# A change to a kernel

A Trainium2 kernel in raw Bass. Each change is traced through the code before it is run; then its result is given, and at the end why.

## The inputs

From the reference program:

~~~python
kernel_name = 'mk_perceiver_d2_seqx_r8_c82c2b'
~~~

The reference program's inputs, by name, type and shape:

~~~text
x: float32 [128, 32, 128]
ctx_768: float32 [128, 257, 96]
L0_xattn_Wq: float32 [128, 1024]
L0_xattn_Wk: float32 [96, 1024]
L0_xattn_Wv: float32 [96, 1024]
L0_xattn_Wo: float32 [1024, 128]
L0_xattn_bo: float32 [128]
L0_attn_Wq: float32 [128, 16, 64]
L0_attn_Wk: float32 [128, 16, 64]
L0_attn_Wv: float32 [128, 16, 64]
L0_attn_Wo: float32 [16, 64, 128]
L0_attn_proj: float32 [64, 64]
L0_attn_W1: float32 [128, 512]
L0_attn_b1: float32 [512]
L0_attn_W2: float32 [512, 128]
L0_attn_b2: float32 [128]
L0_attn_ln1_g: float32 [128]
L0_attn_ln1_b: float32 [128]
L0_attn_ln2_g: float32 [128]
L0_attn_ln2_b: float32 [128]
L0_ffn_gate_w: float32 [8, 128]
L0_ffn_w1: float32 [8, 128, 128]
L0_ffn_b1: float32 [8, 128]
L0_ffn_w2: float32 [8, 128, 128]
L0_ffn_b2: float32 [8, 128]
L0_ffn_w3: float32 [8, 128, 128]
L0_ffn_b3: float32 [8, 128]
L0_ffn_sw1: float32 [256, 128]
L0_ffn_sw2: float32 [256, 128]
L0_ffn_sw3: float32 [128, 256]
L1_xattn_q_w: float32 [128, 128]
L1_xattn_q_b: float32 [128]
L1_xattn_kv_w: float32 [96, 256]
L1_xattn_kv_b: float32 [256]
L1_xattn_proj_w: float32 [128, 128]
L1_xattn_proj_b: float32 [128]
L1_attn_Wq: float32 [128, 128]
L1_attn_Wk: float32 [128, 128]
L1_attn_Wv: float32 [128, 128]
L1_attn_Wo: float32 [128, 128]
L1_attn_bo: float32 [128]
L1_ffn_gate_w: float32 [32, 128]
L1_ffn_expert_gate: float32 [32, 64, 128]
L1_ffn_expert_up: float32 [32, 64, 128]
L1_ffn_expert_down: float32 [32, 128, 64]
L1_ffn_shared_gate_w: float32 [64, 128]
L1_ffn_shared_up_w: float32 [64, 128]
L1_ffn_shared_down_w: float32 [128, 64]
~~~

## The kernel

This version passes the check below. Parts that the changes do not touch are left out, as marked.

~~~python
from contextlib import ExitStack
import numpy as np
import concourse.bass as bass
from concourse import mybir
F32 = mybir.dt.float32
F32R = mybir.dt.float32r
ACT = mybir.ActivationFunctionType
ALU = mybir.AluOpType
AX = mybir.AxisListType
B, N, D = 128, 32, 128
P = 128
T = B * N // P
SEQ = P // N
C, CA = 96, 97
NK = 257
H = 16
# ... lines 17 to 23 left out
FF = 512
E0, E1 = 8, 32
# ... lines 26 to 39 left out
        self.ident = sb("ident", [P, P])
        self.sems = []
        self.ps = ctx.enter_context(nc.psum_tensor("ps", [P, 8, 512], F32))
    def sem(self, name):
        self.sems.append(self.nc.alloc_semaphore(name))
        return self.sems[-1]
# ... lines 46 to 70 left out
def split(nc, dve, hi, lo, src, count, n):
    nc.vector.tensor_copy(hi, src).then_inc(count, 1)
    dve.wait_ge(count, n + 1)
    return nc.vector.tensor_tensor(lo, src, hi.bitcast(F32), ALU.subtract)
# ... lines 75 to 78 left out
def stage_xattn(nc, k, w, ctx_q, ctx_k, ctx_l, last_mask, scratch, next_loads, x_dram, ident):
    name = "l0"
    with ExitStack() as ctx:
        sb = lambda n, s: ctx.enter_context(nc.sbuf_tensor(f"{name}_{n}", s, F32))
        sem = lambda n: k.sem(f"{name}_{n}")
        ps = k.ps
# ... lines 85 to 114 left out
        S_B, W_B = 0, 4
        Q_B, Y_B, X_B = S_B, W_B, W_B + 1
# ... lines 117 to 124 left out
        out_mm, x_ok, last_ok = sem("out_mm"), sem("x_ok"), sem("last_ok")
        m_in, cleared, w_out, lw_in = sem("m_in"), sem("cleared"), sem("w_out"), sem("lw_in")
        counted, next_in, lp_ok, lp_set, lt_ok = sem("counted"), sem("next_in"), sem("lp_ok"), sem("lp_set"), sem("lt_ok")
# ... lines 128 to 140 left out
        def _(sp):
# ... lines 142 to 179 left out
            early_tiles, few = 8, -(-len(next_loads) // 6)
# ... lines 181 to 429 left out
        def _(act):
# ... lines 431 to 470 left out
            for n in range(NQ):
                for par in range(2):
                    for g in range(2):
                        made_a = ps[:, 2 * par + g, :].rearrange("p (r c n) -> p c r n", r=2, c=2)
                        to = A2[:, n, par:HG:2, 2 * N * g:2 * N * g + 2 * N].rearrange("p c (r m) -> p c r m", r=2)
# ... lines 476 to 515 left out
def heads_weights(nc, ctx, w, ctx_t, ctx_l, last_mask):
    sizes = {"ka": [CA, D], "va": [CA, D], "wq": [P, D], "wo": [P, D], "hm4": [P, HG], "head_mask": [P, H], "qb": [P, 1]}
    sb = lambda n, size: ctx.enter_context(nc.sbuf_tensor(f"l1_{n}", size, F32))
    bufs = {n: sb(n, size) for n, size in sizes.items()}
    bufs["ctxl"], bufs["last_m"], bufs["ctxT"] = sb("ctxl", [CA, B]), sb("last_m", [P, SEQ]), sb("ctxT", [CA, 3, SEQ * NK])
    loads = [(bufs[n], w[n]) for n in sizes] + [(bufs["ctxl"], ctx_l), (bufs["last_m"], last_mask)]
# ... lines 522 to 524 left out
def stage_heads(nc, k, w, bufs, ctx_t, scratch, next_loads):
    name = "l1"
    with ExitStack() as ctx:
        sb = lambda n, s: ctx.enter_context(nc.sbuf_tensor(f"{name}_{n}", s, F32))
        sem = lambda n: k.sem(f"{name}_{n}")
        ps = k.ps
# ... lines 531 to 551 left out
        S_B, T_B, KV_B, O_B = 0, 4, 6, 7
        X_AT, Q_AT, OUT_AT = 0, P, 2 * P
# ... lines 554 to 558 left out
        lt_ok, last_ok, out_mm, x_ok = sem("lt_ok"), sem("last_ok"), sem("out_mm"), sem("x_ok")
        cleared, lp_set, w_out, lw_in, next_in = sem("cleared"), sem("lp_set"), sem("w_out"), sem("lw_in"), sem("next_in")
# ... lines 561 to 839 left out
        def _(pool):
            def last_keys(t, j):
                nc.gpsimd.tensor_copy(kv[:, j, :, K_W:NK], klast[:, bass.ds(SEQ * t, SEQ)][:, :, None]).then_inc(kl_ok, 1)
            def spread(t, j):
                pool.wait_ge(q_sb, t + 1)
                shape = [P, SEQ, HG, N]
# ... lines 846 to 875 left out
def performer_weights(nc, ctx, w):
    sizes = {"wqT": [P, H // 2, D], "wkT": [P, H // 2, D], "projT": [P, DH0], "wq": [P, H * DH0], "wk": [P, H * DH0],
# ... lines 878 to 880 left out
    bufs = {n: ctx.enter_context(nc.sbuf_tensor(f"enc_{n}", size, F32)) for n, size in sizes.items()}
    return bufs, [(bufs[n], w[n]) for n in sizes]
def stage_performer(nc, k, bufs, kept):
    dn = float(DH0) ** -0.25
    with ExitStack() as ctx:
        sb = lambda n, s: ctx.enter_context(nc.sbuf_tensor(f"enc_{n}", s, F32))
        ps = k.ps
# ... lines 888 to 890 left out
        w1, w2, b1, rows = [bufs[n] for n in ("w1", "w2", "b1", "rows")]
        with ExitStack() as att:
            sb = lambda n, s: att.enter_context(nc.sbuf_tensor(f"enc_{n}", s, F32))
            sbr = lambda n, s: att.enter_context(nc.sbuf_tensor(f"enc_{n}", s, F32R))
            sem = lambda n: k.sem(f"enc_{n}")
            wo = bufs["wo"]
            wide = sbr("wide", [P, 10, H * DH0])
# ... lines 898 to 900 left out
            NG = T // 4
# ... lines 902 to 925 left out
            xf = ek[:, :].rearrange("p (j q) -> p j q", j=2)
# ... lines 927 to 929 left out
            X_B, PAIRS = 6, (0, 4, 2)
# ... lines 931 to 1089 left out
            def _(act):
# ... lines 1091 to 1140 left out
                def turned(g):
# ... lines 1142 to 1144 left out
                    nc.scalar.copy(xf[:, g % 2, :], ps[:, X_B + g % 2, :]).then_inc(xf_ok, 1)
# ... lines 1146 to 1168 left out
            def _(dve):
# ... lines 1170 to 1178 left out
                def exponent_q(t, j):
                    dve.wait_ge(cc_ok, t + 1)
                    nc.vector.tensor_tensor(heads(eq[:, j, :]), heads(both(BC)),
                                            cc[:, :, None].to_broadcast([P, H, DH0]), ALU.subtract).then_inc(sub_ok, 1)
                def exponent_k(t, j, turns):
                    dve.wait_ge(back[j], 16 * turns)
                    dve.wait_ge(dk_ok, t + 1)
                    nc.vector.tensor_tensor(heads(ek[:, :]), heads(dash[:, j, :]),
                                            dk[:, :, None].to_broadcast([P, H, DH0]), ALU.subtract).then_inc(subk_ok, 1)
# ... lines 1188 to 1222 left out
                def weights_low(n, w):
                    for par in range(2):
                        dve.wait_ge(pk_hi, 2 * n + par + 1)
                        nc.vector.scalar_tensor_tensor(wide_half(2 * w + 1, par), made_half(n, par), dn,
                                                       wide_half(2 * w, par).bitcast(F32), ALU.mult,
                                                       ALU.subtract).then_inc(pk_ok, 1)
# ... lines 1229 to 1256 left out
            def _(pool):
# ... lines 1258 to 1263 left out
                def halve(g):
# ... lines 1265 to 1268 left out
                    nc.gpsimd.tensor_tensor(group_of(1, g), x4, group_of(0, g).bitcast(F32), ALU.subtract).then_inc(xl_ok, 1)
                def halve_weights(n, w, src):
                    nc.gpsimd.tensor_copy(wide[:, 2 * w, :], src[:, :]).then_inc(halves, 1)
                    pool.wait_ge(halves, 2 * n + 1)
                    nc.gpsimd.tensor_tensor(wide[:, 2 * w + 1, :], src[:, :], wide[:, 2 * w, :].bitcast(F32),
                                            ALU.subtract).then_inc(halves, 1)
# ... lines 1275 to 1279 left out
        with ExitStack() as net:
            sb = lambda n, s: net.enter_context(nc.sbuf_tensor(f"net_{n}", s, F32))
            sem = lambda n: k.sem(f"net_{n}")
            PART = 4
            NG = T // PART
            w1g, cols = sb("w1g", [P, FF]), bufs["cols"]
# ... lines 1286 to 1293 left out
            c_ok, xb_ok, half_set, p_ok, var_ok, root_ok, f_ok, fa_ok, g_ok, x_ok = [sem(n) for n in (
                "c_ok xb_ok half_set p_ok var_ok root_ok f_ok fa_ok g_ok x_ok").split()]
            (ln, w_mm, set_ok, n_ok, tr_mm, tr_ok, up_mm, low_ok, m_ok, h_ok, y_mm, y_ok, base_ok, sum_ok) = [sem(n) for n in (
                "ln w_mm set_ok n_ok tr_mm tr_ok up_mm low_ok m_ok h_ok y_mm y_ok base_ok sum_ok").split()]
            T_B, U_B, Y_B = 0, 2, 6
# ... lines 1299 to 1304 left out
            def _(pe):
# ... lines 1306 to 1310 left out
                def up(g, j, c, reused):
                    if reused:
                        pe.wait_ge(h_ok, NF * g + c - NF + 1)
                    nc.tensor.matmul(ps[:, U_B + c, :], w1g[:, c * P:c * P + P], nT[:, j, :], start=True,
                                     stop=True).then_inc(up_mm, 1)
                def down(g, j, n):
                    if n == 0:
                        pe.wait_ge(h_ok, NF * g + NF)
# ... lines 1319 to 1355 left out
            def _(dve):
                nc.vector.memset(ones[:, :], 1.0).then_inc(set_ok, 1)
                nc.vector.tensor_scalar(w1g[:, :], w1[:, :], cols[:, 0:1], None, ALU.mult).then_inc(set_ok, 1)
                rstd_dve(nc, k, dve, ln, EPS_ENC)
                def normal(g, j):
                    for n in range(PART):
                        t = PART * g + n
                        nc.vector.tensor_scalar(n4[:, j, n, :], at(res, t), k.mean[:, bass.ds(t, 1)],
                                                k.rstd[:, bass.ds(t, 1)], ALU.subtract, ALU.mult).then_inc(n_ok, 1)
                def elu(g, j, c):
                    dve.wait_ge(m_ok, NF * g + c + 1)
                    nc.vector.scalar_tensor_tensor(hT[:, j, c, :], ps[:, U_B + c, :], up_bias[:, c:c + 1], m[:, c % 2, :],
                                                   ALU.add, ALU.max).then_inc(h_ok, 1)
# ... lines 1369 to 1398 left out
                def count_x(g):
                    dve.wait_ge(x_ok, g + 1)
# ... lines 1401 to 1423 left out
                nc.vector.tensor_tensor(b1p[:, :], ps[:, Y_B, 0:NF], b1[:, :], ALU.add).then_inc(sum_ok, 1)
# ... lines 1425 to 1428 left out
                nc.vector.tensor_tensor(row[:, :], rows[:, 1, :], ps[:, Y_B + 1, 0:D], ALU.subtract).then_inc(sum_ok, 1)
                dve.wait_ge(sum_ok, 4)
                nc.vector.tensor_tensor(row[:, :], row[:, :], rows[:, 2, :], ALU.add).then_inc(sum_ok, 1)
# ... lines 1432 to 1434 left out
            def _(act):
                rstd_act(nc, k, act, ln)
                def final(g, j):
                    act.wait_ge(f_ok, g + 1)
                    if g > 1:
                        act.wait_ge(x_ok, g - 1)
# ... lines 1441 to 1445 left out
                def turned(g, j):
                    act.wait_ge(tr_mm, g + 1)
                    nc.scalar.copy(nT[:, j, :], ps[:, T_B + j, :]).then_inc(tr_ok, 1)
# ... lines 1449 to 1454 left out
                def expo(g, c, reused):
                    act.wait_ge(low_ok, NF * g + c + 1)
                    if reused:
                        act.wait_ge(h_ok, NF * g + c - 1)
# ... lines 1459 to 1478 left out
            def _(pool):
                wide = [P, PART, D]
                def base(g, j):
# ... lines 1482 to 1487 left out
                    nc.gpsimd.tensor_tensor(r, r, row[:, None, :].to_broadcast(wide), ALU.add).then_inc(base_ok, 1)
                    nc.gpsimd.tensor_tensor(xs, xs, rows[:, 4:5, :].to_broadcast(wide), ALU.add).then_inc(xb_ok, 1)
# ... lines 1490 to 1502 left out
                def added(g, j):
                    pool.wait_ge(fa_ok, g + 1)
                    n, xs = f4[:, j, :, :], part_of(k.x, g)
                    nc.gpsimd.tensor_tensor(n, n, rows[:, 3:4, :].to_broadcast(wide), ALU.mult).then_inc(g_ok, 1)
                    pool.wait_ge(g_ok, g + 1)
                    pool.wait_ge(xb_ok, g + 1)
                    nc.gpsimd.tensor_tensor(xs, n, xs, ALU.add).then_inc(x_ok, 1)
# ... lines 1510 to 1516 left out
def ranked_mask(nc, dve, count, s, gt, eq, lower, mask, n, keep, base):
    shape = [P, T, n, n]
# ... lines 1519 to 1522 left out
    nc.vector.tensor_tensor(eq, eq, lower[:, None, :, :].to_broadcast(shape), ALU.mult).then_inc(count, 1)
# ... lines 1524 to 1530 left out
def router_logits(nc, k, ctx, name, gate, gate_in, n_experts, logits, sb, sem):
    xn, xnT = sb("xn_r", [P, 2, D]), sb("xnT_r", [P, 2, P])
    xn_ok, xt_mm, xt_sb, lg_mm = sem("xn_ok_r"), sem("xt_mm_r"), sem("xt_sb_r"), sem("lg_mm")
    ps = k.ps
    def tensor(pe):
        pe.sem_inc(xt_mm, 2)
        pe.sem_inc(lg_mm, 2)
        with pe.Fori(0, T // 2) as i:
            for j in range(2):
                pe.wait_ge(xn_ok, 2 * i + j + 1)
                nc.tensor.transpose(ps[:, j, 0:P], xn[:, j, :], k.ident[:, :]).then_inc(xt_mm, 1)
# ... lines 1542 to 1550 left out
    def scalar(act):
        with act.Fori(0, T // 2) as i:
            for j in range(2):
                act.wait_ge(xt_mm, 2 * i + j + 3)
                act.wait_ge(lg_mm, 2 * i + j + 1)
                nc.scalar.copy(xnT[:, j, :], ps[:, j, 0:P]).then_inc(xt_sb, 1)
    return tensor, vector, scalar, lg_mm
def stage_moe0(nc, k, w, next_loads, gains_d):
    ED, NG, UNITS = E0 * D, T // 4, 10
    NV, RANK_OPS = NG * UNITS, 7
    SHARED = (4, 9)
    with ExitStack() as ctx:
        sb = lambda n, s: ctx.enter_context(nc.sbuf_tensor(f"m0_{n}", s, F32))
        sbr = lambda n, s: ctx.enter_context(nc.sbuf_tensor(f"m0_{n}", s, F32R))
        sem = lambda n: k.sem(f"m0_{n}")
        ps = k.ps
        gate, lower = sb("gate", [P, E0]), sb("lower", [P, E0, E0])
# ... lines 1568 to 1570 left out
        wide = sbr("wide", [P, 4, ED])
        xn4, xf = sb("xn4", [P, 2, 4, D]), sb("xf", [P, T, P])
# ... lines 1573 to 1577 left out
        sw_wide, xg = sbr("sw_wide", [P, 2, 4 * P]), sbr("xg", [P, 2, 2, 512])
        xh_ok, xl_ok = sem("xh_ok"), sem("xl_ok")
        scaled = sb("scaled", [P, 3, 2, 512])
        hh, g3 = sb("hh", [P, 4, 512]), sb("g3", [P, 4, 512])
        yb, acc = sb("yb", [P, 3, 512]), sb("acc", [P, 2, 512])
        (g_in, w_in, ln, sh_set, xv_ok, xa_ok, xt_mm, xf_ok, lg_mm, st0, ex0_ok, st, ex_ok, rk) = [
            sem(n) for n in "g_in w_in ln sh_set xv_ok xa_ok xt_mm xf_ok lg_mm st0 ex0_ok st ex_ok rk".split()]
        wh_ok, wl_ok, ba_ok, c_mm, c_ok, ct_ready = [sem(n) for n in "wh_ok wl_ok ba_ok c_mm c_ok ct_ready".split()]
        constT_mm, next_in = sem("constT_mm"), sem("next_in")
        cb_ok, ct_mm, ct_ok, ct_out = sem("cb_ok"), sem("ct_mm"), sem("ct_ok"), sem("ct_out")
        back = [[sem(f"back{j}{n}") for n in range(4)] for j in range(2)]
        (sc_ok, g_mm, u_mm, act_ok, g3_ok, sh_ok, dn_mm, y_ok, acc_ok, at_mm, x_ok) = [sem(n) for n in (
            "sc_ok g_mm u_mm act_ok g3_ok sh_ok dn_mm y_ok acc_ok at_mm x_ok").split()]
        UP, X2, ACC = 0, 4, 6
        X_B, L_B, FIRST_B = 0, X2 + 1, X2
        loads = [(w1, w["w1"]), (w3, w["w3"]), (bcols, w["bcols"]), (sw12, w["sw12"]), (w2, w["w2"]), (sw3, w["sw3"])]
# ... lines 1594 to 1602 left out
        def _(sp):
            sp.dma_start(gate[:, :], w["gate"]).then_inc(g_in, 16)
            sp.dma_start(lower[:, :, :], w["lower"]).then_inc(g_in, 16)
# ... lines 1606 to 1617 left out
            for g in range(NG):
                spread(g)
                if g == 1:
                    for dst, src in next_loads:
                        sp.dma_start(dst[:], src).then_inc(next_in, 16)
            sp.wait_ge(next_in, 16 * len(next_loads))
        @block.tensor
        def _(pe):
# ... lines 1626 to 1632 left out
            def turn_gains(g, bank):
# ... lines 1634 to 1638 left out
                if g > 2:
                    pe.wait_ge(x_ok, g - 2)
# ... lines 1641 to 1644 left out
            def up(v):
# ... lines 1646 to 1654 left out
                for half, done in ((0, g_mm), (1, u_mm)):
# ... lines 1656 to 1661 left out
                    product(nc, ps[:, b + half, :], left, [xg[:, g % 2, m, :] for m in range(2)]).then_inc(done, 1)
            def down(v):
                g = v // UNITS
                if is_shared(v):
                    c = SHARED.index(v % UNITS)
                    pe.wait_ge(sh_ok, shared_no(v) + 1)
                    if c == 0:
                        pe.wait_ge(ct_ok, min(g + 2, NG))
                        if g > 1:
                            pe.wait_ge(x_ok, g - 1)
# ... lines 1672 to 1675 left out
                    last.then_inc(dn_mm, 1)
                else:
# ... lines 1678 to 1682 left out
                    nc.tensor.matmul(ps[:, X2 + n % 2, :], w2[:, e * D:e * D + D], hh[:, v % 4, :],
                                     start=True, stop=True).then_inc(dn_mm, 1)
# ... lines 1685 to 1702 left out
            def turn_consts():
                pe.wait_ge(c_ok, 2)
                nc.tensor.transpose(ps[0:E0, ACC + 1, 0:P], const[:, :], k.ident[:, :]).then_inc(constT_mm, 1)
# ... lines 1706 to 1749 left out
        def _(act):
# ... lines 1751 to 1758 left out
            def turned(g):
                act.wait_ge(xt_mm, g + 1)
                nc.scalar.copy(xf[:, 4 * g:4 * g + 4, :], four(X_B + g % 2)).then_inc(xf_ok, 1)
            def weights_high():
                act.wait_ge(w_in, LOADED)
                for n, src in enumerate((w1, w3)):
                    nc.scalar.copy(wide[:, 2 * n, :], src[:, :]).then_inc(wh_ok, 1)
                nc.scalar.copy(sw_wide[:, 0, :], sw12[:, :]).then_inc(wh_ok, 1)
            def input_high(g):
# ... lines 1768 to 1770 left out
                nc.scalar.copy(xg[:, g % 2, 0, :], turned_in(g)).then_inc(xh_ok, 1)
            def gains_out(g):
                act.wait_ge(ct_mm, g + 1)
                if g > 2:
                    act.wait_ge(ct_out, 16 * g - 32)
                    act.wait_ge(dn_mm, UNITS * (g - 2) + 3)
                nc.scalar.copy(ct[:, g % 3, :], ps[0:2 * E0, ACC + max(g - 1, 0) % 2, :]).then_inc(ct_ok, 1)
            def activated(v):
                if v > 3:
                    act.wait_ge(dn_mm, v - 3)
                if is_shared(v):
                    act.wait_ge(g_mm, v + 1)
                    nc.scalar.activation(hh[:, v % 4, :], ps[:, UP + 2 * (v % 2), :], ACT.Silu).then_inc(act_ok, 1)
# ... lines 1784 to 1812 left out
            for v in range(NV):
                g, i = v // UNITS, v % UNITS
                activated(v)
                if v == 5:
                    act.wait_ge(constT_mm, 1)
                    nc.scalar.copy(const_T[:, :], ps[0:E0, ACC + 1, 0:P]).then_inc(ct_ready, 1)
# ... lines 1819 to 1825 left out
        def _(dve):
# ... lines 1827 to 1832 left out
            def centred(t0, t1, bank, s):
# ... lines 1834 to 1838 left out
                nc.vector.tensor_tensor(lg[:, t0:t1, :], logits, mx[:, t0:t1, None].to_broadcast(broad),
                                        ALU.subtract).then_inc(s, 1)
# ... lines 1841 to 1848 left out
            shape = [P, 4, E0, E0]
# ... lines 1850 to 1861 left out
            def kept(g):
# ... lines 1863 to 1865 left out
                nc.vector.tensor_scalar(comb[:, g % 2, :, 0:E0], mask[:, :, :], 2.0, 1.0, ALU.is_lt,
                                        ALU.subtract).then_inc(cb_ok, 1)
# ... lines 1868 to 1879 left out
            def input_low(g):
                dve.wait_ge(xh_ok, g + 1)
                nc.vector.tensor_tensor(xg[:, g % 2, 1, :], turned_in(g), xg[:, g % 2, 0, :].bitcast(F32),
                                        ALU.subtract).then_inc(xl_ok, 1)
# ... lines 1884 to 1888 left out
            def weighed(v):
                n = expert_no(v)
                g, e = n // E0, n % E0
                dve.wait_ge(dn_mm, v + 1)
                dve.wait_ge(g3_ok, n + 1)
                if e == 0:
                    if g > 1:
                        dve.wait_ge(at_mm, g - 1)
                    to = acc[:, g % 2, :]
                else:
# ... lines 1899 to 1901 left out
                    to = yb[:, m % 3, :]
                nc.vector.scalar_tensor_tensor(to, ps[:, X2 + n % 2, :], bcols[:, 1, e:e + 1], g3[:, n % 4, :], ALU.add,
                                               ALU.mult).then_inc(y_ok, 1)
            def out(g):
                dve.wait_ge(at_mm, g + 1)
                xg = k.x[:, 4 * g:4 * g + 4, :]
                nc.vector.tensor_tensor(xg, ps[:, ACC + g % 2, :].rearrange("p (t d) -> p t d", t=4), xg,
                                        ALU.add).then_inc(x_ok, 1)
            def count(g):
                dve.wait_ge(x_ok, g + 1)
# ... lines 1912 to 1937 left out
            for v in range(NV):
# ... lines 1939 to 1961 left out
            weighed(NV - 2)
# ... lines 1963 to 1965 left out
        def _(pool):
            def ranked(g):
                base = RANK_OPS * g
                pool.wait_ge(rk, base + 2)
                nc.gpsimd.tensor_tensor(eq[:, :, :, :], eq[:, :, :, :], lower[:, None, :, :].to_broadcast([P, 4, E0, E0]),
# ... lines 1971 to 1986 left out
            def weights_low(n, src):
                pool.wait_ge(wh_ok, n + 1)
                nc.gpsimd.tensor_tensor(wide[:, 2 * n + 1, :], src[:, :], wide[:, 2 * n, :].bitcast(F32),
                                        ALU.subtract).then_inc(wl_ok, 1)
# ... lines 1991 to 1993 left out
            pool.wait_ge(wh_ok, 3)
            nc.gpsimd.tensor_tensor(sw_wide[:, 1, :], sw12[:, :], sw_wide[:, 0, :].bitcast(F32),
                                    ALU.subtract).then_inc(wl_ok, 1)
            for v in range(NV + 3):
# ... lines 1998 to 2002 left out
                if i == 4 and g < NG - 2:
                    ranked(g + 2)
def alibi_weights(nc, ctx, w):
# ... lines 2006 to 2017 stand in the diff
        sb = lambda n, s: ctx.enter_context(nc.sbuf_tensor(f"al_{n}", s, F32))
        sem = lambda n: k.sem(f"al_{n}")
        ps = k.ps
# ... lines 2021 to 2027 stand in the diff
        xn, xnT = sb("xn", [P, D]), sb("xnT", [P, 2, P])
        kq = sb("kq", [P, 2, P])
        kbd = sb("kbd", [P, SEQ, HG, N])
# ... lines 2031 to 2035 left out
        (ln, set_ok, xn_ok, xt_mm, xt_sb, kq_mm, kq_ok, v_mm, v_ok, kbd_ok, bo_ok, s_mm, mx_ok, sub_ok, exp_ok, pt_ok,
         o_mm, rec_ok, o_ok, at_mm, at_ok, wo_mm, x_ok) = [sem(n) for n in (
             "ln set_ok xn_ok xt_mm xt_sb kq_mm kq_ok v_mm v_ok kbd_ok bo_ok s_mm mx_ok sub_ok exp_ok pt_ok "
             "o_mm rec_ok o_ok at_mm at_ok wo_mm x_ok").split()]
        S_B, KQ_B, V_B, O_B, X_B = 0, 4, 5, 6, 7
# ... lines 2041 to 2043 left out
        block = ctx.enter_context(nc.Block())
# ... lines 2045 to 2051 left out
        def run(eng, step):
            everything, within = steps(step)
            with eng.Fori(0, (T - 6) // 2) as i:
                step(2 * i + 2, 0, everything)
                step(2 * i + 3, 1, everything)
            for t in range(T - 4, T + 1):
# ... lines 2058 to 2063 stand in the diff
                sp.dma_start(dst[:], src).then_inc(next_in, 16)
            sp.wait_ge(next_in, 16 * len(next_loads))
        @block.tensor
        def _(pe):
            def scores(t):
                pe.wait_ge(sub_ok, t + 1)
                pe.nop(nofuse=True)
                for hg in range(HG):
                    r = N * hg
                    for b in range(SEQ):
                        nc.tensor.matmul(ps[N * b:N * b + N, S_B + hg, 0:HG * N], k.ident[r:r + N, r:r + N],
                                         alibi[r:r + N, HG * hg:HG * hg + HG, :], start=True, stop=False)
                pe.wait_ge(kbd_ok, t + 1)
                pe.nop(nofuse=True)
# ... lines 2078 to 2090 left out
            def values(t, j):
                pe.wait_ge(pt_ok, t + 1)
                pe.wait_ge(v_ok, t + 2)
                pe.nop(nofuse=True)
# ... lines 2095 to 2100 left out
            def step(t, j, has):
                if has(1):
                    scores(t + 1)
                if has(-1):
                    pe.wait_ge(o_ok, t)
                    pe.wait_ge(x_ok, t)
                    nc.tensor.transpose(ps[:, X_B, A_AT:A_AT + P], o[:, :, :].rearrange("p h d -> p (h d)"),
                                        k.ident[:, :]).then_inc(at_mm, 1)
                if has(3):
                    pe.wait_ge(xn_ok, t + 4)
                    nc.tensor.transpose(ps[:, X_B, 0:P], xn[:, :], k.ident[:, :]).then_inc(xt_mm, 1)
# ... lines 2112 to 2130 left out
        def _(act):
# ... lines 2132 to 2134 left out
            def step(t, j, has):
                if has(3):
                    act.wait_ge(xt_mm, t + 4)
                if has(-1):
                    act.wait_ge(at_mm, t)
                    nc.scalar.copy(aT[:, :], ps[:, X_B, A_AT:A_AT + P]).then_inc(at_ok, 1)
                if has(3):
                    nc.scalar.copy(xnT[:, 1 - j, :], ps[:, X_B, 0:P]).then_inc(xt_sb, 1)
                if has(1):
                    act.wait_ge(v_mm, t + 2)
                    nc.scalar.copy(va[:, 1 - j, :, 0:DH1],
                                   ps[:, V_B, 0:P].rearrange("p (h d) -> p h d", h=H)).then_inc(v_ok, 1)
                if has(2):
                    act.wait_ge(kq_mm, t + 3)
                    nc.scalar.copy(kq[:, :, :], ps[:, KQ_B, 0:2 * P].rearrange("p (a q) -> p a q", a=2)).then_inc(kq_ok, 1)
# ... lines 2150 to 2152 left out
                if has(4):
                    normal(t + 4)
                if not has(4) and has(0):
                    m, cols = part(t + 4 - T)
# ... lines 2157 to 2162 stand in the diff
            normal(0)
            run(act, step)
        @block.vector
        def _(dve):
# ... lines 2167 to 2171 left out
            def exponents(t):
# ... lines 2173 to 2176 left out
                nc.vector.tensor_tensor(by_head(e[:, :, :]), s_all,
                                        by_head(mx[:, :, None]).to_broadcast([P, HG, HG, N]),
                                        ALU.subtract).then_inc(sub_ok, 1)
            def residual(t):
# ... lines 2181 to 2183 left out
                nc.vector.tensor_tensor(xt, ps[:, X_B, W_AT:W_AT + D], xt, ALU.add).then_inc(x_ok, 1)
# ... lines 2185 to 2188 left out
            def count(t):
                dve.wait_ge(x_ok, t + 2)
                nc.vector.nop(nofuse=True)
# ... lines 2192 to 2211 left out
            dve.sem_inc(x_ok, 1)
            run(dve, step)
        @block.gpsimd
        def _(pool):
            def step(t, j, has):
                if has(2):
                    pool.wait_ge(kq_ok, t + 3)
                    shape = [P, SEQ, HG, N]
                    nc.gpsimd.tensor_tensor(kbd[:, :, :, :], kq[:, 0, :].rearrange("p (b n) -> p b n", b=SEQ)[
                        :, :, None, :].to_broadcast(shape), hm4[:, None, :, None].to_broadcast(shape),
                        ALU.mult).then_inc(kbd_ok, 1)
                    xt = at(k.x, t + 2)
                    nc.gpsimd.tensor_tensor(xt, xt, bo[:, :], ALU.add).then_inc(bo_ok, 1)
                if not has(4) and has(0):
                    m, cols = part(t + 4 - T)
# ... lines 2227 to 2243 stand in the diff
        sc = sb("sc", [P, T, E1])
        rest, ms = sb("rest", [P, 4, E1]), sb("ms", [P, 4, E1])
        gs, gm, top = sb("gs", [P, 4, 8]), sb("gm", [P, 4, 8]), sb("top", [P, 4, 8])
        tot = sb("tot", [P, 4])
# ... lines 2248 to 2259 stand in the diff
        four = lambda b: ps[:, b, :].rearrange("p (t q) -> p t q", t=4)
        rows_of = lambda c: P if c < NCH - 1 else I1
        block_of = lambda c: [n for n, (a, b) in enumerate(BLOCKS) if a <= c < b][0]
        units = [(v, v // NCH, v % NCH) for v in range(NV)]
        block = ctx.enter_context(nc.Block())
        @block.sync
        def _(sp):
            by_tile = out_dram.rearrange("(t p) d -> p t d", p=P)
            pairs = comb_d[0:E1, :].rearrange("(c two) n -> two c n", two=2)
# ... lines 2269 to 2272 left out
            def spread(g, n):
                a, b = BLOCKS[n]
                whole = min(b, NCH - 1)
                if g:
                    sp.wait_ge(h_ok, NCH * (g - 1) + b)
# ... lines 2278 to 2281 left out
                if b > whole:
                    src = comb_d[E1:NX, 512 * g:512 * g + 512]
                    sp.dma_start(cb[0:I1, whole, :], src.to_broadcast([I1, 512])).then_inc(back[n], 16)
            def result(a, b, g):
                sp.wait_ge(x_ok, g + 1)
# ... lines 2287 to 2296 left out
        def _(pe):
            def route(g):
                pe.wait_ge(xf_ok, g + 1)
                for n in range(4):
                    t = 4 * g + n
                    bank, at_t = (L_B + t // 16 if g else FIRST_B), (t % 16) * E1
                    last = nc.tensor.matmul(ps[:, bank, at_t:at_t + E1], xf[:, t, :], gate[:, :], start=True, stop=True)
                last.then_inc(lg_mm, 1)
            def turn_combined(g):
# ... lines 2306 to 2308 left out
                pe.nop(nofuse=True)
                for n in range(4):
                    last = nc.tensor.transpose(ps[0:NX, CT_B, n * P:n * P + P], comb[:, 4 * g + n, :], k.ident[:, :])
                last.then_inc(ct_mm, 1)
            def up(v, g, c):
                rows, b = rows_of(c), GU_B + 2 * (v % 2)
# ... lines 2315 to 2317 left out
                    pe.wait_ge(hh_ok, v - 1)
                pe.nop(nofuse=True)
                for half, done in ((0, g_mm), (1, u_mm)):
                    product(nc, ps[0:rows, b + half, :], [wide[:, 2 * half + m, c * P:c * P + rows] for m in range(2)],
# ... lines 2322 to 2335 stand in the diff
                if g > 1:
                    pe.wait_ge(xf_ok, g - 1)
                pe.wait_ge(xv_ok, g + 1)
                pe.wait_ge(xa_ok, g + 1)
                for n in range(4):
                    last = nc.tensor.transpose(ps[:, X_B + g % 2, n * P:n * P + P], xn4[:, g % 2, n, :], k.ident[:, :])
# ... lines 2342 to 2348 left out
            for v, g, c in units:
                if v == 1:
                    pe.wait_ge(sg_sc, 3)
                up(v, g, c)
                if v >= LAG:
# ... lines 2354 to 2361 stand in the diff
                if g > 1:
                    act.wait_ge(xt_mm, g - 1)
                for n in (2, 3):
                    t = 4 * g + n
# ... lines 2366 to 2368 left out
            def turned(g):
                act.wait_ge(xt_mm, g + 1)
                nc.scalar.copy(turned_in(g), four(X_B + g % 2)).then_inc(xf_ok, 1)
            def sigmoids(bank, t0, t1):
                act.wait_ge(lg_mm, t1 // 4)
                nc.scalar.activation(sc[:, t0:t1, :].rearrange("p t e -> p (t e)"),
                                     ps[:, bank, t0 % 16 * E1:((t1 - 1) % 16 + 1) * E1], ACT.Sigmoid).then_inc(sg_sc, 1)
            def combined_out(g):
# ... lines 2377 to 2379 left out
                nc.scalar.copy(ct[:, :], ps[0:NX, CT_B, :]).then_inc(ct_ok, 1)
            def silu(v, g, c):
                rows = rows_of(c)
                act.wait_ge(g_mm, v + 1)
# ... lines 2384 to 2389 stand in the diff
            for g in range(NG):
                if g < NG - 1:
                    normal(g + 1)
                turned(g)
                if g == 1:
                    sigmoids(FIRST_B, 0, 4)
                if g == 6:
                    combined_out(0)
            sigmoids(L_B, 4, 16)
# ... lines 2399 to 2406 stand in the diff
                if g > 1:
                    dve.wait_ge(xt_mm, g - 1)
                for n in (0, 1):
                    last = normalise(nc, k, xn4[:, g % 2, n, :], 4 * g + n)
                last.then_inc(xv_ok, 1)
            def low(g):
                dve.wait_ge(xh_ok, g + 1)
                nc.vector.tensor_tensor(group(1, g), turned_in(g), group(0, g).bitcast(F32),
                                        ALU.subtract).then_inc(xl_ok, 1)
            def rank(g, part):
# ... lines 2417 to 2427 left out
                elif part == 2:
                    dve.wait_ge(rk, base + 3)
                    nc.vector.tensor_tensor(eq[:, :, :, :], eq[:, :, :, :], lower[:, None, :, :].to_broadcast([P, 4, 8, 8]),
# ... lines 2431 to 2443 left out
                elif part == 6:
                    dve.wait_ge(rk, base + 8)
                    nc.vector.nop(nofuse=True)
# ... lines 2447 to 2449 left out
                elif part == 7:
                    dve.wait_ge(rk, base + 9)
                    nc.vector.nop(nofuse=True)
# ... lines 2453 to 2462 left out
                else:
# ... lines 2464 to 2468 left out
                    nc.vector.tensor_tensor(of(comb)[:, :, 0:E1], rest[:, :, :], tot[:, :, None].to_broadcast([P, 4, E1]),
                                            ALU.mult).then_inc(cb_ok, 1)
            def up(v, g, c):
                rows = rows_of(c)
# ... lines 2473 to 2485 stand in the diff
            nc.vector.scalar_tensor_tensor(shift[:, :], k.mean[:, :], -1.0, k.rstd[:, :], ALU.mult,
                                           ALU.mult).then_inc(sh_ok, 1)
            parts = {2: (0, 1), 3: (2, 3, 4), 4: (5, 6, 7), 5: (8, 9)}
# ... lines 2489 to 2495 left out
                    rank(0, part)
            low(0)
            low(1)
# ... lines 2499 to 2510 stand in the diff
            def high(g):
                pool.wait_ge(xf_ok, g + 1)
                nc.gpsimd.tensor_copy(group(0, g), turned_in(g)).then_inc(xh_ok, 1)
            def weigh(v, g, c):
                rows, n = rows_of(c), block_of(c)
                pool.wait_ge(hh_ok, v + 1)
                pool.wait_ge(back[n], 16 * (3 if n == len(BLOCKS) - 1 else 2) * (g + 1))
                if v and (c == 0 or c == NCH - 1):
# ... lines 2519 to 2528 stand in the diff
        with ExitStack() as layer0:
            enc, enc_loads = performer_weights(nc, layer0, {n[2:]: a for n, a in d.items() if n.startswith("e_")})
            stage_xattn(nc, k, {n[3:]: a for n, a in d.items() if n.startswith("a0_")},
                        d["ctx_q"], d["ctx_k"], d["ctx_l"], d["last_mask1"], scratch, enc_loads, d["x"], d["ident"])
            stage_performer(nc, k, enc, kept)
        k.clear_sems()
        with ExitStack() as layer1:
            heads, heads_loads = heads_weights(nc, layer1, {n[3:]: a for n, a in d.items() if n.startswith("a1_")},
                                               d["ctx_t"], d["ctx_l"], d["last_mask1"])
# ... lines 2538 to 2545 stand in the diff
    rows = lambda a, n=P: np.broadcast_to(np.asarray(a), (n, np.asarray(a).shape[-1]))
    x = np.asarray(v["x"]).reshape(B * N, D)
    c = np.asarray(v["ctx_768"])
# ... lines 2549 to 2555 left out
    pad = lambda a: np.concatenate([a, np.zeros((a.shape[0], 1), f)], axis=1)
    two = lambda a: a.reshape(H // 2, P, a.shape[1]).transpose(1, 0, 2)
    d = {"x": x, "ident": np.eye(P, dtype=f), "ctx_t": ctx_t, "ctx_q": ctx_q, "ctx_k": ctx_k, "ctx_l": ctx_l}
# ... lines 2559 to 2572 left out
    d["last_mask1"] = last_mask.copy()
# ... lines 2574 to 2583 left out
    d["e_rows"] = np.stack([rows(v[n]) for n in ("L0_attn_ln1_g", "L0_attn_ln1_b", "L0_attn_b2", "L0_attn_ln2_g",
                                                 "L0_attn_ln2_b")], axis=1)
    lower = np.broadcast_to(np.tril(np.ones((8, 8), f), -1), (P, 8, 8))
# ... lines 2587 to 2590 left out
    d["m_gate"], d["m_lower"] = np.asarray(v["L0_ffn_gate_w"]).T, lower
# ... lines 2592 to 2595 left out
    d["s_bo"] = rows(v["L1_attn_bo"])
# ... lines 2597 to 2601 left out
    both = lambda e, sh: np.concatenate([np.asarray(v[e]).reshape(E1 * I1, D), np.asarray(v[sh])]).T
    d["g_gate"], d["g_lower"] = np.asarray(v["L1_ffn_gate_w"]).T, lower
    d["g_wg"] = both("L1_ffn_expert_gate", "L1_ffn_shared_gate_w")
    d["g_wu"] = both("L1_ffn_expert_up", "L1_ffn_shared_up_w")
    wd = np.zeros(((E1 + 2) * I1, D), f)
    wd[:E1 * I1] = np.asarray(v["L1_ffn_expert_down"]).transpose(0, 2, 1).reshape(E1 * I1, D)
    wd[E1 * I1:(E1 + 1) * I1] = np.asarray(v["L1_ffn_shared_down_w"]).T
    d["g_wd"] = wd.reshape(E1 // 2 + 1, P, D).transpose(1, 0, 2)
    return {n: np.ascontiguousarray(a) for n, a in d.items()}
def kernel(**inputs):
# ... lines 2612 to 2615 left out
    aps = {n: nc.dram_tensor(f"in_{n}", a.shape, mybir.dt.from_np(a.dtype), kind="ExternalInput").ap()
# ... lines 2617 to 2624 left out
~~~

## The check

Each version is built for the chip and then run in the instruction-level simulator with its race detector on. The run must end, and the outputs must be finite and agree with the reference within bounds. A version can fail by a data race, a semaphore race, a deadlock, NaN or inf, wrong values, a read of memory that it has not written, or a refusal by the build. The simulator fills memory that was never written with NaN and refuses most reads of bytes that still belong to an earlier tile. The race detector takes semaphore waits and drains, with what follows from them, as order. Queue order serves between TensorE's matmuls and transposes, except in the row-tile case below; on another engine it does not order a compute instruction's write after an earlier compute instruction's read, whatever the distance. It also counts as data races, when nothing orders them, two engines on one PSUM bank and 32-partition quadrant, reads included; two matmuls from different row tiles of one tiling mode into one bank and quadrant; and two Pool instructions in which different Q7 cores both read or both write the same 16 partitions, the cores being counted from each operand's start partition. A wait on an engine's compute instruction covers its earlier compute instructions. Most reads of SBUF or PSUM bytes last written under another tensor's name are refused, padding included.

## Change 1, to the kernel above

~~~diff
--- before.py
+++ after.py
@@ -2006,12 +2006,15 @@
     sizes = [(n, [P, D]) for n in ("wq", "wk", "wv", "wo", "bo")] + [("alibi", [P, H, N]), ("hm4", [P, HG])]
     bufs = [ctx.enter_context(nc.sbuf_tensor(f"al_{n}", size, F32)) for n, size in sizes]
     return bufs, [(b, w[n]) for b, (n, size) in zip(bufs, sizes)]
-def moe1_weights(nc, ctx, w):
+def moe1_weights(nc, ctx, raw, w):
     cols = (E1 + 1) * I1
-    sizes = {"wg": [P, cols], "wu": [P, cols], "wd": [P, E1 // 2 + 1, D], "gate": [P, E1], "lower": [P, 8, 8]}
-    bufs = {n: ctx.enter_context(nc.sbuf_tensor(f"m1_{n}", size, F32)) for n, size in sizes.items()}
-    loads = [(bufs[n], w[n]) for n in sizes]
-    bufs["wide"] = ctx.enter_context(nc.sbuf_tensor("m1_wide", [P, 4, cols], F32R))
+    down = [P, E1 // 2 + 1, D]
+    sizes = {"gate": [P, E1], "lower": [P, 8, 8], "wg": [P, cols], "wu": [P, cols], "wd": down}
+    bufs = {"wide": ctx.enter_context(nc.sbuf_tensor("m1_wide", [P, 4, cols], F32R)),
+            "wds": ctx.enter_context(nc.sbuf_tensor("m1_wds", [P, 2] + down[1:], F32R))}
+    for n, size in sizes.items():
+        bufs[n] = (raw if n[0] == "w" else ctx).enter_context(nc.sbuf_tensor(f"m1_{n}", size, F32))
+    loads = [(bufs[n], w[n]) for n in ("wg", "wu", "wd", "gate", "lower")]
     return bufs, loads
 def stage_alibi(nc, k, bufs, moe, next_loads):
     with ExitStack() as ctx:
@@ -2021,7 +2024,8 @@
         wq, wk, wv, wo, bo, alibi, hm4 = bufs
         wide, raw = moe["wide"], (moe["wg"], moe["wu"])
         HALF = wide.shape[-1] // 2
-        next_in, wh_ok = sem("next_in"), sem("wh_ok")
+        wds, wd = moe["wds"], moe["wd"]
+        next_in, wh_ok, dh_ok = sem("next_in"), sem("wh_ok"), sem("dh_ok")
         DA = DH1 + 1
         wqs = sb("wqs", [P, D])
         shift = sb("shift", [P, T])
@@ -2058,6 +2062,9 @@
                 step(t, t % 2, within(t))
         def part(n):
             return n // 2, slice(HALF * (n % 2), HALF * (n % 2) + HALF)
+        def down_part(n):
+            n_units = wds.shape[2]
+            return slice(n * n_units // 4, (n + 1) * n_units // 4)
         @block.sync
         def _(sp):
             for dst, src in next_loads:
@@ -2157,6 +2164,8 @@
                     if t == T - 4:
                         act.wait_ge(next_in, 16 * len(next_loads))
                     nc.scalar.copy(wide[:, 2 * m, cols], raw[m][:, cols]).then_inc(wh_ok, 1)
+                    few = down_part(t + 4 - T)
+                    nc.scalar.copy(wds[:, 0, few, :], wd[:, few, :]).then_inc(dh_ok, 1)
             act.sem_inc(v_ok, 1)
             rstd_act(nc, k, act, ln)
             act.wait_ge(set_ok, 3)
@@ -2227,17 +2236,21 @@
                     pool.wait_ge(wh_ok, t + 5 - T)
                     nc.gpsimd.tensor_tensor(wide[:, 2 * m + 1, cols], raw[m][:, cols], wide[:, 2 * m, cols].bitcast(F32),
                                             ALU.subtract)
+                    few = down_part(t + 4 - T)
+                    pool.wait_ge(dh_ok, t + 5 - T)
+                    nc.gpsimd.tensor_tensor(wds[:, 1, few, :], wd[:, few, :], wds[:, 0, few, :].bitcast(F32), ALU.subtract)
             run(pool, step)
 def stage_moe1(nc, k, bufs, out_dram, comb_d):
     NX, NG, NCH, RANK_OPS = E1 + 1, T // 4, E1 // 2 + 1, 14
-    NV, TURN_AT, LAG = NG * NCH, 10, 2
+    NV, TURN_AT, LAG, OUT_AT = NG * NCH, 10, 3, 4
+    SHARE = 128
     BLOCKS = [(0, 2), (2, 6), (6, 12), (12, NCH)]
     with ExitStack() as ctx:
         sb = lambda n, s: ctx.enter_context(nc.sbuf_tensor(f"m1_{n}", s, F32))
         sbr = lambda n, s: ctx.enter_context(nc.sbuf_tensor(f"m1_{n}", s, F32R))
         sem = lambda n: k.sem(f"m1_{n}")
         ps = k.ps
-        wd, wide, gate, lower = [bufs[n] for n in ("wd", "wide", "gate", "lower")]
+        wds, wide, gate, lower = [bufs[n] for n in ("wds", "wide", "gate", "lower")]
         xs = sbr("xs", [P, T, 2, P])
         xn4, xf = sb("xn4", [P, 2, 4, D]), sb("xf", [P, T, P])
         shift = sb("shift", [P, T])
@@ -2248,12 +2261,16 @@
         gt, eq = sb("gt", [P, 4, 8, 8]), sb("eq", [P, 4, 8, 8])
         comb, ct, cb = sb("comb", [P, T, NX]), sb("ct", [NX, 512]), sb("cb", [P, NCH, 512])
         sg, hh = sb("sg", [P, 2, 512]), sb("hh", [P, 3, 512])
+        hs = [sbr(f"hs{m}", [P, 2, 512]) for m in range(2)]
+        yT = xf[:, 0:4, :].rearrange("p t n -> p (t n)")
         (ln, sh_ok, xv_ok, xa_ok, xt_mm, xf_ok, xh_ok, xl_ok, lg_mm, sg_sc, ones_ok, rk) = [sem(n) for n in (
             "ln sh_ok xv_ok xa_ok xt_mm xf_ok xh_ok xl_ok lg_mm sg_sc ones_ok rk").split()]
         (g_mm, u_mm, sg_ok, hh_ok, h_ok, dn_mm, cb_ok, ct_mm, ct_ok, ct_out, x_ok, stored) = [sem(n) for n in (
             "g_mm u_mm sg_ok hh_ok h_ok dn_mm cb_ok ct_mm ct_ok ct_out x_ok stored").split()]
+        (hi_ok, lo_ok, ls_ok, yo_ok, yt_mm) = [sem(n) for n in (
+            "hi_ok lo_ok ls_ok yo_ok yt_mm").split()]
         back = [sem(f"back{n}") for n in range(len(BLOCKS))]
-        GU_B, CT_B, ACC = 0, 4, 6
+        GU_B, CT_B, Y_B, ACC = 0, 4, 5, 6
         X_B, L_B, FIRST_B = 0, 2, 5
         turned_in = lambda g: xf[:, 4 * g:4 * g + 4, :]
         group = lambda m, g: xs[:, 4 * g:4 * g + 4, m, :]
@@ -2322,14 +2339,25 @@
                             [group(m, g) for m in range(2)]).then_inc(done, 1)
             def down(v, g, c):
                 rows = rows_of(c)
-                pe.wait_ge(h_ok, v + 1)
+                pe.wait_ge(lo_ok, v + 1)
+                pe.wait_ge(ls_ok, v + 1)
                 if c == 0 and g > 1:
-                    pe.wait_ge(x_ok, g - 1)
+                    pe.wait_ge(yo_ok, g - 1)
+                pe.nop(nofuse=True)
+                hi, lo = [hs[m][0:rows, v % 2, :] for m in range(2)]
+                wd_h, wd_l = [wds[0:rows, m, c, :] for m in range(2)]
+                to = ps[:, ACC + g % 2, :]
+                nc.tensor.matmul(to, wd_h, hi, start=c == 0, stop=False)
+                nc.tensor.matmul(to, wd_l, hi, start=False, stop=False)
+                nc.tensor.matmul(to, wd_h, lo, start=False, stop=c == NCH - 1).then_inc(dn_mm, 1)
+            def turn_out(g):
+                pe.wait_ge(yo_ok, g + 1)
+                if g:
+                    pe.wait_ge(x_ok, g)
                 pe.nop(nofuse=True)
                 for n in range(4):
-                    last = nc.tensor.matmul(ps[:, ACC + g % 2, n * P:n * P + D], hh[0:rows, v % 3, n * P:n * P + P],
-                                            wd[0:rows, c, :], start=c + n == 0, stop=c == NCH - 1 and n == 3)
-                last.then_inc(dn_mm, 1)
+                    last = nc.tensor.transpose(ps[:, Y_B, n * P:n * P + P], yT[:, n * P:n * P + P], k.ident[:, :])
+                last.then_inc(yt_mm, 1)
             keep_clock(nc, k, ACC + 1, 8)
             for g in range(NG):
                 keep_clock(nc, k, ACC + 1, 1)
@@ -2354,8 +2382,11 @@
                     down(*units[v - LAG])
                 if c == TURN_AT and g < NG - 1:
                     turn_combined(g + 1)
+                if c == OUT_AT and g:
+                    turn_out(g - 1)
             for v, g, c in units[NV - LAG:]:
                 down(v, g, c)
+            turn_out(NG - 1)
         @block.scalar
         def _(act):
             def normal(g):
@@ -2384,6 +2415,17 @@
                 if v > 1:
                     act.wait_ge(hh_ok, v - 1)
                 nc.scalar.activation(sg[0:rows, v % 2, :], ps[0:rows, GU_B + 2 * (v % 2), :], ACT.Silu).then_inc(sg_ok, 1)
+            def high(v, g, c):
+                rows = rows_of(c)
+                act.wait_ge(h_ok, v + 1)
+                if v > 1:
+                    act.wait_ge(dn_mm, v - 1)
+                nc.scalar.copy(hs[0][0:rows, v % 2, :], hh[0:rows, v % 3, :]).then_inc(hi_ok, 1)
+            def out_turned(g):
+                act.wait_ge(dn_mm, NCH * g + NCH)
+                if g:
+                    act.wait_ge(yt_mm, g)
+                nc.scalar.copy(yT[:, :], ps[:, ACC + g % 2, :]).then_inc(yo_ok, 1)
             rstd_act(nc, k, act, ln)
             act.wait_ge(sh_ok, 1)
             normal(0)
@@ -2399,8 +2441,14 @@
             sigmoids(L_B + 1, 16, 32)
             for v, g, c in units:
                 silu(v, g, c)
+                if v:
+                    high(*units[v - 1])
+                if c == LAG and g:
+                    out_turned(g - 1)
                 if c == TURN_AT and g < NG - 1:
                     combined_out(g + 1)
+            high(*units[NV - 1])
+            out_turned(NG - 1)
         @block.vector
         def _(dve):
             def normal(g):
@@ -2473,13 +2521,20 @@
                 dve.wait_ge(sg_ok, v + 1)
                 dve.wait_ge(u_mm, v + 1)
                 if v > 2:
-                    dve.wait_ge(dn_mm, v - 2)
+                    dve.wait_ge(lo_ok, v - 2)
+                if v > 2:
+                    dve.wait_ge(ls_ok, v - 2)
                 nc.vector.tensor_tensor(hh[0:rows, v % 3, :], ps[0:rows, GU_B + 2 * (v % 2) + 1, :], sg[0:rows, v % 2, :],
                                         ALU.mult).then_inc(hh_ok, 1)
+            def rest_of(v, g, c):
+                rows = rows_of(c)
+                hi, lo = [hs[m][0:rows, v % 2, SHARE:512] for m in range(2)]
+                dve.wait_ge(hi_ok, v + 1)
+                nc.vector.tensor_tensor(lo, hh[0:rows, v % 3, SHARE:512], hi.bitcast(F32), ALU.subtract).then_inc(lo_ok, 1)
             def out(g):
-                dve.wait_ge(dn_mm, NCH * g + NCH)
+                dve.wait_ge(yt_mm, g + 1)
                 xg = k.x[:, 4 * g:4 * g + 4, :]
-                nc.vector.tensor_tensor(xg, ps[:, ACC + g % 2, :].rearrange("p (t d) -> p t d", t=4), xg,
+                nc.vector.tensor_tensor(xg, ps[:, Y_B, :].rearrange("p (t d) -> p t d", t=4), xg,
                                         ALU.add).then_inc(x_ok, 1)
             nc.vector.memset(comb[:, :, E1:NX], 1.0).then_inc(ones_ok, 1)
             rstd_dve(nc, k, dve, ln, EPS_LN)
@@ -2499,12 +2554,15 @@
             dve.wait_ge(sg_sc, 3)
             for v, g, c in units:
                 up(v, g, c)
-                if c == LAG and g:
+                if v:
+                    rest_of(*units[v - 1])
+                if c == OUT_AT + 1 and g:
                     out(g - 1)
                 if c < 10 and g < NG - 1:
                     rank(g + 1, c)
                 if c == 12 and 0 < g < NG - 1:
                     low(g + 1)
+            rest_of(*units[NV - 1])
             out(NG - 1)
         @block.gpsimd
         def _(pool):
@@ -2519,10 +2577,18 @@
                     pool.wait_ge(h_ok, v)
                 h = hh[0:rows, v % 3, :]
                 nc.gpsimd.tensor_tensor(h, h, cb[0:rows, c, :], ALU.mult).then_inc(h_ok, 1)
+            def rest_of(v, g, c):
+                rows = rows_of(c)
+                hi, lo = [hs[m][0:rows, v % 2, 0:SHARE] for m in range(2)]
+                pool.wait_ge(hi_ok, v + 1)
+                nc.gpsimd.tensor_tensor(lo, hh[0:rows, v % 3, 0:SHARE], hi.bitcast(F32), ALU.subtract).then_inc(ls_ok, 1)
             for g in range(NG):
                 high(g)
             for v, g, c in units:
                 weigh(v, g, c)
+                if v:
+                    rest_of(*units[v - 1])
+            rest_of(*units[NV - 1])
 def program(nc, d, out, scratch, kept, combined):
     with ExitStack() as ctx:
         k = Core(nc, ctx)
@@ -2538,8 +2604,9 @@
             stage_moe0(nc, k, {n[2:]: a for n, a in d.items() if n.startswith("m_")}, heads_loads, combined)
             al, al_loads = alibi_weights(nc, layer1, {n[2:]: a for n, a in d.items() if n.startswith("s_")})
             stage_heads(nc, k, {n[3:]: a for n, a in d.items() if n.startswith("a1_")}, heads, d["ctx_t"], scratch, al_loads)
-            moe, moe_loads = moe1_weights(nc, layer1, {n[2:]: a for n, a in d.items() if n.startswith("g_")})
-            stage_alibi(nc, k, al, moe, moe_loads)
+            with ExitStack() as raw:
+                moe, moe_loads = moe1_weights(nc, layer1, raw, {n[2:]: a for n, a in d.items() if n.startswith("g_")})
+                stage_alibi(nc, k, al, moe, moe_loads)
             stage_moe1(nc, k, moe, out, combined)
 def layout(v):
     f = np.float32
~~~

### Trace

1. Hunks in order.
- `moe1_weights`: `raw` added; `wds` [P,2,17,D] F32R new; `gate`, `lower` moved earlier; `wg`, `wu`, `wd` go to the `raw` stack.
- `stage_alibi`: sem `dh_ok`, `down_part`, an ACT copy into `wds[:,0]`, a Pool subtract into `wds[:,1]`.
- `stage_moe1` constants: LAG 3, OUT_AT 4, SHARE 128, Y_B 5; buffers `hs` (two [P,2,512] F32R); `yT` a view of `xf[:,0:4]`; five sems.
- PE: `down` makes three matmuls into a whole ACC bank; `turn_out` transposes into bank 5.
- ACT: `high`, `out_turned`. DVE: new waits in `up`, `rest_of`, `out` from Y_B. Pool: `rest_of`. `program`: nested `raw` stack.

2. Sizes. `g_wd` is 34·I1 rows reshaped to 17·128, so I1 = 64, NCH = 17, T = 32, NG = 8, NV = 136; `rows_of(16)` = 64. In moe1 the raw weights gave back 8448+8448+8704 = 25600 bytes; `wds` takes 17408 and `hs` 8192, together 25600. The moe1 sum is therefore unchanged. In alibi growth is 17408 bytes; wide, wds, raw, gate and lower come to 77184, and the named x, heads and alibi buffers add tens of KiB. The full total cannot be formed, but nothing printed brings it near 208 KiB.

3. Do the stacks nest? `wide`, `wds`, `gate`, `lower` enter `layer1` first, then the three raw tensors; `raw` closes after `stage_alibi` returns. Its DMA completions are awaited by `sp.wait_ge(next_in, ...)`, and the alibi block has ended before moe1's new tensors cover those bytes. moe1 no longer names `wd`. No freed name is read.

4. Is all of `wds` written? `down_part` gives 0:4, 4:8, 8:12, 12:17 for t = 28..31, the trips where `not has(4) and has(0)`. ACT at t=28 waits `next_in` 16·5 before both copies. Pool waits `dh_ok` 1..4 before reading each high half, and reaches the loaded `wd` through the same increment. Every chunk has both halves before moe1.

5. Shapes of `down`. Stationary `wds[0:rows,m,c,:]` is rows×128, moving `hs` is rows×512, output [128 features, 512 tokens], one bank. Both operands are F32R. `start=c == 0` stands only on the first of three, so one group per bank clears once; c=1..16 accumulate; the last carries stop. The sum is Wh·h + Wl·h + Wh·l, only low·low being dropped. `turn_out` turns each 128 block of `yT` back to token×feature, and `out` reads it as (t d). This agrees with the old layout.

6. Slots of `hh`, v%3. At v=3 DVE overwrites slot 0. Readers of hh(0): ACT `high(0)`, DVE and Pool `rest_of(0)`, plus Pool `weigh(0)`. The waits `lo_ok` ≥ 1 and `ls_ok` ≥ 1 cover both residuals; each waited `hi_ok` 1, and `high(0)` waited `h_ok` 1. At v=135 they are 133, the count of rest_of(132). All four accesses are ordered.

7. Slots of `hs`, v%2. `high(2)` waits `dn_mm` ≥ 1, so down(0) has read slot 0; down(0) itself waited `lo_ok` 1 and `ls_ok` 1, so the residual readers of the high half are finished too. The low writers wait `hi_ok` 3 and inherit this. Columns 0:128 belong to Pool, 128:512 to DVE: disjoint and complete. PE waits both counters before reading.

8. The 64-row chunk: v=16 writes and reads only `[0:64]` in hh, hs and wds. Could Pool's mixed row counts cross cores? `rest_of(15)`, 128 rows, and `rest_of(16)`, 64 rows, both start at partition 0, so core k keeps the same 16 partitions, and they write different slots. No cross-core access arises.

9. Bank ACC+g%2. down at c=0 of g=2 waits `yo_ok` ≥ 1, which is out_turned(0). `out_turned(g)` waits `dn_mm` ≥ 17g+17 while PE goes on in the other bank. For g=0 and 1 only `keep_clock` on the same engine preceded. Bank 5: the first `turn_out(0)` comes after PE's `sg_sc` 3 wait, hence after ACT's reading of FIRST_B; later ones wait `x_ok` ≥ g, so DVE has finished the previous `out`. DVE reads after `yt_mm` g+1.

10. Does `yT` overwrite live data? It is the group 0 part of `xf`. Readers: PE route(0), Pool high(0), DVE low(0), all issued before the unit loops. The first write follows `dn_mm` ≥ 17, which needed later instructions of DVE (`lo_ok`) and Pool (`ls_ok`). Unit-phase `low(g+1)` starts at group 2. Later writes wait `yt_mm` ≥ g. Same tensor name, fully written before the transpose.

11. Can the engines block one another? At trip v: PE up(v) needs hh of v-2 by its printed wait, then issues down(v-3), which needs the residuals of v-3. ACT silu(v) needs up(v); high(v-1) needs weigh(v-1) and down(v-3). DVE up(v) needs silu(v) and the residuals of v-3; rest_of(v-1) needs high(v-1). Pool weigh(v) needs up(v). Taking v=3: up(3), down(0) [residuals made at v=1], silu(3), high(2) waits dn_mm 1, rest_of(2). Every edge points back. v=0 to 2 have the guards `if v`, `v > 1`, `v > 2`, `v >= LAG`.

12. Group turn, g=1: PE issues down(16) at v=19, c=2. ACT out_turned(0) at c=3 waits dn_mm 17; PE turn_out(0) at c=4 waits yo_ok 1; DVE out(0) at c=5 waits yt_mm 1. In the tail: downs 133..135, ACT high(135) and out_turned(7), PE turn_out(7) waiting x_ok 7 from out(6) at c=5 of g=7, DVE rest_of(135), out(7). It finishes.

13. SP: does the later `x_ok` close a cycle through `result` and `spread`? out(g-1) now needs weigh up to 17g+4, so `back[0]` and `back[1]` of group g. If `result(g-1)` stood ahead of `spread(g, 1)` on SP this would stop. Lines 2287 to 2296 are left out, so their order cannot be fixed. `spread(g, n)` waits only on `h_ok` of group g-1, which lets every spread of g stand before that result. No cycle is shown.

14. Semaphores: six more, each new counter with one incrementing engine, all counts rising monotonically. The printed names of this layer leave room.

15. Weighing: no fault is visible. The riskiest new access is the reuse of `xf` group 0 as `yT`, closed by `act.wait_ge(dn_mm, NCH * g + NCH)`; beside it the `hh` reuse, closed by the `lo_ok` and `ls_ok` waits. The remaining doubt is the unseen SP order. The forecast is a pass.

Verdict before the run: it passes the check (chance of passing: 84 in 100).

### Result

The version passed the check. It also gave the right result on a Trainium2 chip.

## Why change 1 passed

A near version failed with a data race:

~~~text
RaceCondition: Single-core race (core 0)
WRITE(m1_hh) without proper synchronization with prior op READ(m1_hh) which is Pool instruction #940, but this WRITE is only synchronized with Pool instructions through #939.
Prior Instruction I-17724 :  PL TensorTensor wait:S[m1_hi_ok]>=1 out=[dt.float32r@m1_hs1_set:[[1024, 128], [1, 128]]] in=[dt.float32@m1_hh_set:[[1536, 128], [1, 128]], dt.float32@m1_hs0_set:[[1024, 128], [1, 128]]] op=AluOpType.subtract  update:S[m1_ls_ok]++1
[cut]
~~~

From that version to this one:

~~~diff
--- before.py
+++ after.py
@@ -2521,8 +2521,8 @@
                 dve.wait_ge(sg_ok, v + 1)
                 dve.wait_ge(u_mm, v + 1)
-                if v > 3:
-                    dve.wait_ge(lo_ok, v - 3)
-                if v > 3:
-                    dve.wait_ge(ls_ok, v - 3)
+                if v > 2:
+                    dve.wait_ge(lo_ok, v - 2)
+                if v > 2:
+                    dve.wait_ge(ls_ok, v - 2)
                 nc.vector.tensor_tensor(hh[0:rows, v % 3, :], ps[0:rows, GU_B + 2 * (v % 2) + 1, :], sg[0:rows, v % 2, :],
                                         ALU.mult).then_inc(hh_ok, 1)
~~~

The easiest place to break is the reuse of `hh`, which has three slots. Unit v writes `hh[0:rows, v % 3, :]` on DVE, and the slot's previous unit is v-3. Formerly `dve.wait_ge(dn_mm, v - 2)` protected it, because PE read `hh` last. Now PE reads `hs`, while `high` on ACT and both `rest_of` functions read `hh`.

`ls_ok` reaches v-2 only after Pool's `rest_of` of v-3, and `lo_ok` does the same for DVE's share. Both residuals waited on `hi_ok`, so ACT's copy is covered too.

The near version asked for v-3 under `if v > 3`. At v=3 it had neither wait. The message names Pool #940, waiting `S[m1_hi_ok]>=1` and updating `m1_ls_ok`: `rest_of` of unit 0. Pool issues `weigh` of units 0 and 1 before it, so #939 is `weigh` of unit 1. ACT's `high` of unit 1 waits `h_ok` 2 before `silu` of unit 3, which carries that order to DVE and no further. The message does not print the write's instruction; it is likely DVE's `up` at v=3.

The deciding rule, from the check and the message, is that a write needs synchronisation with an earlier read of the same bytes. The trainium skill's overview agrees that unsynced concurrent access is a hazard. The near version on a chip: not run.

The trace in hindsight. The forecast was right. Step 6 decided it: at v=3 both counters must reach 1, and at v=135 they must reach 133, the count after `rest_of` of unit 132. Step 7 closed the partner buffer `hs`, and step 11 the cycle these waits might have formed. Step 13 rested on left-out lines: its "waits only on `h_ok` of group g-1" covers only the printed wait of `spread`. Step 14's room for semaphores and step 2's alibi total were estimates. The result settles that this version builds, fits and ends without deadlock, and a chip run also gave the right result.

To carry over. When a consumer moves from a rotating buffer to a copy of it, re-derive the buffer's reuse wait from its new last readers: with three slots, writing unit v needs the count that the reader of unit v-3 leaves, v-2.
